# A change to a kernel

A Trainium2 kernel in Tile for eight cores. Each change is traced through the code before it is run; then its result is given, and at the end why.

## The inputs

From the reference program:

~~~python
kernel_name = 'mk_sandwich_d1_jaxref_r4_da796e'
~~~

The reference program's inputs, by name, type and shape, before any split over the cores:

~~~text
L0_attn_x: bfloat16 [8, 512, 512]
L0_attn_w_attn: bfloat16 [512, 1536]
L0_attn_b_attn: bfloat16 [1536]
L0_attn_w_proj: bfloat16 [512, 512]
L0_attn_b_proj: bfloat16 [512]
L0_ffn_w_fc: bfloat16 [2048, 512]
L0_ffn_w_proj: bfloat16 [512, 2048]
~~~

## The kernel

This version passes the check below.

~~~python
from contextlib import ExitStack
from concourse import mybir, bass
from concourse.libnrt import PhysicalAddress, get_dma_mask_from_physical, logical_to_physical_core_id
BF = mybir.dt.bfloat16
F32 = mybir.dt.float32
I32 = mybir.dt.int32
ACT = mybir.ActivationFunctionType
ALU = mybir.AluOpType
AX = mybir.AxisListType
ET = mybir.EngineType
T, E, H, HD, F = 512, 512, 16, 32, 2048
NT = T // 128
NE = E // 128
BUSY = (ET.PE, ET.Activation, ET.DVE, ET.Pool)
GROUPS = [list(range(8))]
ROOT_E = 22.625
V_SCALE = ROOT_E / E ** 0.5
def input_shard_spec():
    a = ("core_a", "core_b", "hbm")
    return {
        "L0_attn_x": (a, None, None),
        "L0_ffn_w_fc": (a, None),
        "L0_ffn_w_proj": (None, a),
    }
def kernel(tc, ins, outs):
    nc = tc.nc
    out = outs[0]
    V, S, G, PE = nc.vector, nc.scalar, nc.gpsimd, nc.tensor
    with ExitStack() as es:
        sb = es.enter_context(tc.sbuf_pool(name="sb", bufs=1))
        wk = es.enter_context(tc.sbuf_pool(name="wk", bufs=3))
        ps = es.enter_context(tc.psum_pool(name="ps", bufs=1))
        xin = ins["L0_attn_x"][0].rearrange("(i p) e -> p i e", p=128)
        wa = ins["L0_attn_w_attn"].rearrange("(c p) (w e) -> p c w e", p=128, w=3)
        x = [sb.tile([128, E], BF, name=f"x{i}") for i in range(NT)]
        wqk = [sb.tile([128, NE, 2, 256], BF, name=f"wqk{k}") for k in range(2)]
        wfc = sb.tile([128, 2, E], BF, name="wfc")
        wpj = sb.tile([128, NE, 256], BF, name="wpj")
        wv = sb.tile([128, NE, E], BF, name="wv")
        wo = sb.tile([128, NE, E], BF, name="wo")
        ba = ins["L0_attn_b_attn"]
        bv = sb.tile([128, E], BF, name="bv")
        nc.sync.dma_start(out=x[0][:], in_=xin[:, 0, :])
        nc.sync.dma_start(out=x[1][:], in_=xin[:, 1, :])
        nc.sync.dma_start(out=wfc[:], in_=ins["L0_ffn_w_fc"].rearrange("(q p) d -> p q d", p=128))
        nc.sync.dma_start(out=wpj[:], in_=ins["L0_ffn_w_proj"].rearrange("(c p) h -> p c h", p=128))
        nc.sync.dma_start(out=wqk[0][:, :, 0, :], in_=wa[:, :, 0, 0:256])
        nc.sync.dma_start(out=wqk[0][:, :, 1, :], in_=wa[:, :, 1, 0:256])
        nc.sync.dma_start(out=wv[:], in_=wa[:, :, 2, :])
        nc.sync.dma_start(out=bv[:], in_=ba[1024:1536].partition_broadcast(128))
        nc.sync.dma_start(out=x[2][:], in_=xin[:, 2, :])
        nc.sync.dma_start(out=x[3][:], in_=xin[:, 3, :])
        nc.sync.dma_start(out=wqk[1][:, :, 0, :], in_=wa[:, :, 0, 256:512])
        nc.sync.dma_start(out=wqk[1][:, :, 1, :], in_=wa[:, :, 1, 256:512])
        nc.sync.dma_start(out=wo[:], in_=ins["L0_attn_w_proj"].rearrange("(c p) e -> p c e", p=128))
        bo = sb.tile([128, E], BF, name="bo")
        nc.sync.dma_start(out=bo[:], in_=ins["L0_attn_b_proj"][:].partition_broadcast(128))
        bqk_r = sb.tile([8, 128], BF, name="bqk_r")
        es.enter_context(tc.manual_schedule(engines={ET.PE, ET.Activation, ET.DVE, ET.Pool}))
        wsrc = sb.tile([128, 128], BF, name="wsrc")
        V.memset(wsrc[:], 0.0)
        ident = sb.tile([128, 128], BF, name="ident")
        G.memset(ident[:], 0.0)
        G.affine_select(ident[:], ident[:], [[-1, 128]], ALU.not_equal, 1.0, base=0, channel_multiplier=1)
        nhalf = sb.tile([128, 8], F32, name="nhalf")
        G.memset(nhalf[:], -0.5)
        eps5 = sb.tile([128, 1], F32, name="eps5")
        G.memset(eps5[:], 1e-5)
        G.dma_start(out=bqk_r[:], in_=ba[0:1024].rearrange("(g p) -> g p", p=128))
        ones_f = sb.tile([128, 128], F32, name="ones_f")
        ones_b = sb.tile([128, 128], BF, name="ones_b")
        vaug = sb.tile([128, NT, H, HD + 1], BF, name="vaug")
        hT = [sb.tile([128, 16, 128], BF, name=f"hT{j}") for j in range(NT)]
        S.activation(nhalf[:, 4:8], nhalf[:, 0:4], ACT.Abs_reciprocal_sqrt)
        warm = ps.tile([128, 512], F32, name="warm", tag="mm", bufs=2)
        def warm_up(n):
            for _ in range(n):
                PE.matmul(warm[:, 0:128], lhsT=wsrc[:], rhs=wsrc[:], start=True, stop=True)
        warm_up(28)
        def rsqrt(dst, src):
            G.tensor_tensor(dst, src, nhalf[:, 0:src.shape[-1]], ALU.pow)
        def rsqrt_plus(dst, src, eps):
            v = wk.tile([128, 1], F32, name="v")
            V.tensor_scalar(v[:], src, eps, None, ALU.add)
            rsqrt(dst, v[:])
        def transpose4(src4, tag="av"):
            t = ps.tile([128, 4, 128], BF, name="tp", tag=tag, bufs=2)
            for c in range(4):
                PE.transpose(t[:, c, :], src4(c), ident[:])
            return t
        xnT = sb.tile([128, NE, T], BF, name="xnT")
        mv = sb.tile([128, NT, 2], F32, name="mv1")
        ve = sb.tile([128, NT], F32, name="ve1")
        r1 = [sb.tile([128, 1], F32, name=f"r1_{k}") for k in range(NT)]
        xsum = sb.tile([128, 2], F32, name="xsum")
        junk = sb.tile([128, 1024], BF, name="junk")
        xn = {}
        def ln_stats(i, act=False):
            st = wk.tile([128, 6], F32, name="st")
            V.bn_stats(st[:], x[i][:])
            V.bn_aggr(mv[:, i, :], st[:])
            if act:
                S.activation(r1[i][:], mv[:, i, 1:2], ACT.Abs_reciprocal_sqrt, bias=eps5[:])
            else:
                rsqrt_plus(r1[i][:], mv[:, i, 1:2], 1e-5)
        def ln_stats_act(i, meanwhile):
            S.activation(junk[:, 0:E], x[i][:], ACT.Copy, accum_out=xsum[:, 0:1])
            meanwhile()
            V.tensor_scalar(mv[:, i, 0:1], xsum[:, 0:1], 1.0 / E, None, ALU.mult)
            V.tensor_scalar(mv[:, i, 1:2], xsum[:, 0:1], -1.0 / E, None, ALU.mult)
            V.scalar_tensor_tensor(ve[:, i:i + 1], mv[:, i, 0:1], mv[:, i, 1:2], eps5[:], ALU.mult, ALU.add)
            S.activation(junk[:, 0:E], x[i][:], ACT.Square, accum_out=xsum[:, 1:2])
            S.activation(r1[i][:], xsum[:, 1:2], ACT.Abs_reciprocal_sqrt, scale=1.0 / E, bias=ve[:, i:i + 1])
        def ln_apply(i):
            xn[i] = wk.tile([128, E], BF, name="xn", bufs=4)
            V.tensor_scalar(xn[i][:], x[i][:], mv[:, i, 0:1], r1[i][:], ALU.subtract, ALU.mult)
        def x_T(i, copy, tag="av"):
            t = transpose4(lambda c: xn[i][:, c * 128:(c + 1) * 128], tag)
            copy(xnT[:, :, i * 128:(i + 1) * 128], t[:])
        def v_proj(i, first=None, tag="mm", between=None):
            p = ps.tile([128, E], F32, name="mm", tag=tag, bufs=2)
            for c in range(NE):
                PE.matmul(p[:], lhsT=xnT[:, c, i * 128:(i + 1) * 128], rhs=wv[:, c, :], start=c == 0, stop=c == NE - 1)
                if c == 2 and between:
                    between()
            if first:
                first()
            V.scalar_tensor_tensor(vaug[:, i, :, 0:HD], p[:].rearrange("p (h d) -> p h d", d=HD), V_SCALE,
                                   bv[:].rearrange("p (h d) -> p h d", d=HD), ALU.mult, ALU.add)
        asum = sb.tile([128, 2], F32, name="asum")
        every_s = sb.tile([128, 8, 2], F32, name="every_s")
        bqk = sb.tile([128, 4, 2], F32, name="bqk")
        w1r = sb.tile([128, NE, 256], BF, name="w1r")
        w2r = sb.tile([128, 2, E], BF, name="w2r")
        def w_transposes(src):
            t = ps.tile([128, 2, 4, 128], BF, name="wt", tag="sc", bufs=2)
            for n in range(2):
                for c in range(4):
                    PE.transpose(t[:, n, c, :], src(n, c), ident[:])
            return t
        qk = [sb.tile([128, 4, 2, 256], BF, name=f"qk{k}") for k in range(2)]
        O = [sb.tile([128, 2, E], BF, name=f"O{j}") for j in range(2)]
        ri_all = sb.tile([128, 8, 2, 4], F32, name="ri_all")
        def qk_proj(half, g, engine=V, between=None, then=None):
            p = ps.tile([128, 2, 256], F32, name="mm", tag="mm", bufs=2)
            for which in range(2):
                w = wqk[g // 2][:, :, which, (g % 2) * 128:(g % 2 + 1) * 128]
                for c in range(NE):
                    PE.matmul(p[:, which, :], lhsT=w[:, c, :], rhs=xnT[:, c, half * 256:half * 256 + 256], start=c == 0, stop=c == NE - 1)
                if which == 0 and between:
                    between()
            if engine is V:
                V.tensor_tensor(qk[half][:, g], p[:], bqk[:, g, :].unsqueeze(2).to_broadcast([128, 2, 256]), ALU.add)
            else:
                for which in range(2):
                    d, b = qk[half][:, g, which], bqk[:, g, which:which + 1]
                    if which and engine != S:
                        if then:
                            then()
                        V.tensor_scalar(d, p[:, which, :], b, None, ALU.add)
                    else:
                        S.activation(d, p[:, which, :], ACT.Identity, bias=b)
        def qk_first(wt1):
            ps_ = [ps.tile([128, 2, 256], F32, name="mm", tag="mm", bufs=2) for _ in range(2)]
            def part(i, *order):
                for g, which in order:
                    for c in range(NE):
                        PE.matmul(ps_[which][:, g, i * 128:i * 128 + 128], lhsT=wqk[0][:, c, which, g * 128:g * 128 + 128],
                                  rhs=xnT[:, c, i * 128:i * 128 + 128], start=c == 0, stop=c == NE - 1)
            part(0, (0, 0), (1, 0), (0, 1), (1, 1))
            part(1, (0, 0), (0, 1), (1, 0), (1, 1))
            tb = ps.tile([128, 8], BF, name="tb", tag="av", bufs=2)
            PE.transpose(tb[:], bqk_r[:], ident[0:8, 0:8])
            V.tensor_copy(w1r[:].rearrange("p c (n o) -> p n c o", n=2), wt1[:])
            V.tensor_copy(bqk[:], tb[:].rearrange("p (w g) -> p g w", w=2))
            for g in range(2):
                S.activation(qk[0][:, g, 0], ps_[0][:, g, :], ACT.Identity, bias=bqk[:, g, 0:1])
                V.tensor_scalar(qk[0][:, g, 1], ps_[1][:, g, :], bqk[:, g, 1:2], None, ALU.add)
            V.tensor_scalar(bv[:], bv[:], V_SCALE, None, ALU.mult)
        with tc.collective(replica_groups=GROUPS, shared_outs=[every_s[:]], sems=1) as cc:
            ln_stats_act(1, lambda: ln_stats(0, True))
            ln_apply(0)
            ln_apply(1)
            G.memset(vaug[:, :, :, HD:HD + 1], ROOT_E)
            G.memset(ones_f[:], 1.0)
            G.memset(ones_b[:], 1.0)
            wt1 = w_transposes(lambda n, c: wfc[:, n, c * 128:(c + 1) * 128])
            x_T(0, V.tensor_copy)
            S.activation(junk[:], wfc[:].rearrange("p c o -> p (c o)"), ACT.Abs, accum_out=asum[:, 0:1])
            S.activation(nhalf[:, 4:8], nhalf[:, 0:4], ACT.Exp)
            wt2 = w_transposes(lambda n, c: wpj[:, c, n * 128:(n + 1) * 128])
            x_T(1, V.tensor_copy)
            V.tensor_copy(w2r[:].rearrange("p n (c o) -> p n c o", c=4), wt2[:])
            S.activation(junk[:], wpj[:].rearrange("p c o -> p (c o)"), ACT.Abs, accum_out=asum[:, 1:2])
            qk_first(wt1)
            cc.remote_dma_broadcast_einops(every_s[:], asum[:], remote_sem=cc.sems[0], repeat="R p f -> S p R f")
            cc.wait_inc(cc.sems[0], 16, acquire=[every_s[:]])
        class Quad:
            def __init__(self, g, half):
                self.g, self.half = g, half
                self.q0 = half * 256
                tiles = [(i, max(self.q0, i * 128)) for i in range(2 * half + 2)]
                self.chunks = [tiles] if half == 0 else [tiles[0:2], tiles[2:4]]
                self.pt = {}
            def scores(self, n):
                g, q0 = self.g, self.q0
                sc = [ps.tile([128, 2, 512], F32, name="sc", tag="sc", bufs=2) for _ in range(2)]
                off = 0
                for i, t0 in self.chunks[n]:
                    w = q0 + 256 - t0
                    for h in range(4):
                        a = 32 * h
                        PE.matmul(sc[h // 2][:, h % 2, off:off + w], lhsT=qk[i // 2][a:a + 32, g, 1, (i % 2) * 128:(i % 2 + 1) * 128],
                                  rhs=qk[self.half][a:a + 32, g, 0, t0 - q0:256], start=True, stop=True, tile_position=(a, 0))
                    off += w
                for pr in range(2):
                    p = wk.tile([128, 2, 512], BF, name="pt", bufs=6)
                    S.activation(p[:, :, 0:off], sc[pr][:, :, 0:off], ACT.Exp)
                    o = 0
                    for i, t0 in self.chunks[n]:
                        self.pt[pr, i] = (p, o, t0)
                        o += q0 + 256 - t0
                    if off < 512:
                        m = p[:].rearrange("p h (c b t) -> p h c b t", c=2, b=2)[:, :, :, 0, :]
                        G.affine_select(m, m, [[0, 2], [0, 2], [1, 128]], ALU.is_ge, 0.0, base=0, channel_multiplier=-1)
            def values(self, out=True):
                g, half = self.g, self.half
                bank = ps.tile([128, 512], F32, name="av", tag="av", bufs=2)
                av = bank[:, 0:8 * HD + 8].rearrange("p (j h d) -> p j h d", j=2, h=4)
                for h in range(4):
                    for jj in range(2):
                        j = 2 * half + jj
                        for i in range(j + 1):
                            p, o, t0 = self.pt[h // 2, i]
                            o += j * 128 - t0
                            PE.matmul(av[:, jj, h, :], lhsT=p[:, h % 2, o:o + 128], rhs=vaug[:, i, 4 * g + h, :], start=i == 0, stop=i == j)
                self.av = av
                if out:
                    self.out()
            def out(self):
                g, half, av = self.g, self.half, self.av
                ri = ri_all[:, half * 4 + g]
                V.reciprocal(ri, av[:, :, :, HD])
                V.tensor_tensor(O[half][:, :, 128 * g:128 * g + 128].rearrange("p j (h d) -> p j h d", d=HD), av[:, :, :, 0:HD],
                                ri.unsqueeze(3).to_broadcast([128, 2, 4, HD]), ALU.mult)
        cnt = sb.tile([128, 1], F32, name="cnt")
        flag = sb.tile([1, 1], I32, name="flag")
        def count_safe():
            lo = wk.tile([128, 64], F32, name="lo", bufs=1)
            f = ri_all[:].rearrange("p u j h -> p (u j h)")
            V.tensor_scalar(lo[:], f, 2.0 ** -60, None, ALU.is_gt)
            V.scalar_tensor_tensor(lo[:], f, 2.0 ** 60, lo[:], ALU.is_lt, ALU.mult, accum_out=cnt[:])
        def set_flag():
            n = ps.tile([1, 1], F32, name="n", tag="av", bufs=2)
            PE.matmul(n[:], lhsT=cnt[:], rhs=ones_f[:, 0:1], start=True, stop=True)
            V.tensor_scalar(flag[:], n[:], 64.0 * 128 - 0.5, None, ALU.is_lt)
        def attention_true_max():
            for h in range(H):
                g, a = h // 4, 32 * (h % 4)
                for half in range(2):
                    av = ps.tile([128, 2, HD + 1], F32, name="av1", tag="sc", bufs=2)
                    for j in (2 * half, 2 * half + 1):
                        w = (j + 1) * 128
                        sc = ps.tile([128, 512], F32, name="sc1", tag="av", bufs=2)
                        for i in range(j + 1):
                            PE.matmul(sc[:, i * 128:(i + 1) * 128], lhsT=qk[half][a:a + 32, g, 0, (j % 2) * 128:(j % 2 + 1) * 128],
                                      rhs=qk[i // 2][a:a + 32, g, 1, (i % 2) * 128:(i % 2 + 1) * 128], start=True, stop=True, tile_position=(a, 0))
                        s = wk.tile([128, E], F32, name="zz", bufs=2)
                        S.mul(s[:, 0:w], sc[:, 0:w], -1.0)
                        G.affine_select(s[:, w - 128:w], s[:, w - 128:w], [[-1, 128]], ALU.is_ge, 3e38, base=0, channel_multiplier=1)
                        nm = wk.tile([128, 1], F32, name="nmu")
                        V.tensor_reduce(nm[:], s[:, 0:w], axis=AX.X, op=ALU.min)
                        p = wk.tile([128, 2, 512], BF, name="pt", bufs=6)
                        S.activation(p[:, 0, 0:w], s[:, 0:w], ACT.Exp, scale=-1.0, bias=nm[:])
                        t = ps.tile([128, 4, 128], BF, name="tp", tag="av", bufs=2)
                        for i in range(j + 1):
                            PE.transpose(t[:, i, :], p[:, 0, i * 128:(i + 1) * 128], ident[:])
                        S.copy(p[:, 1, 0:w], t[:].rearrange("p i t -> p (i t)")[:, 0:w])
                        for i in range(j + 1):
                            PE.matmul(av[:, j % 2, :], lhsT=p[:, 1, i * 128:(i + 1) * 128], rhs=vaug[:, i, h, :], start=i == 0, stop=i == j)
                    ri = wk.tile([128, 2], F32, name="ri")
                    V.reciprocal(ri[:], av[:, :, HD])
                    V.tensor_tensor(O[half][:, :, h * HD:(h + 1) * HD], av[:, :, 0:HD], ri[:].unsqueeze(2).to_broadcast([128, 2, HD]), ALU.mult)
        gam = sb.tile([128, 2], F32, name="gam")
        ig2 = sb.tile([128, 1], F32, name="ig2")
        thr = sb.tile([128, 2], F32, name="thr")
        nthr = sb.tile([128, 2], F32, name="nthr")
        w1m = sb.tile([128, 1024], BF, name="w1m")
        w2m = sb.tile([128, 1024], BF, name="w2m")
        csm = sb.tile([128, 4], F32, name="csm")
        w1T = sb.tile([128, 8, 1024], BF, name="w1T")
        w2T = sb.tile([128, 8, 1024], BF, name="w2T")
        cs8 = sb.tile([128, 8, 4], F32, name="cs8")
        csb = sb.tile([128, E], F32, name="csb")
        tot = sb.tile([128, 2], F32, name="tot")
        def totals():
            V.tensor_reduce(tot[:], every_s[:].rearrange("p r f -> p f r"), axis=AX.X, op=ALU.add)
        def gammas():
            pg = ps.tile([128, 2], F32, name="pg", tag="av", bufs=2)
            PE.matmul(pg[:], lhsT=ones_f[:], rhs=tot[:], start=True, stop=True)
            V.tensor_scalar(gam[:], pg[:], 1.0 / (F * E), None, ALU.mult)
            V.tensor_scalar(thr[:], gam[:], 1e-6, 0.5, ALU.add, ALU.mult)
            V.tensor_scalar(nthr[:], thr[:], -1.0, None, ALU.mult)
        def inv_gamma():
            V.tensor_scalar(ig2[:], gam[:, 1:2], gam[:, 1:2], 1e5, ALU.mult, ALU.mult)
            V.reciprocal(ig2[:], ig2[:])
        lt = sb.tile([128, 1024], BF, name="lt")
        def ternary(k, src, dst):
            f = src[:].rearrange("p c o -> p (c o)")
            V.tensor_scalar(lt[:], f, nthr[:, k:k + 1], None, ALU.is_lt)
            yield
            V.tensor_scalar(dst[:], f, thr[:, k:k + 1], None, ALU.is_gt)
            yield
            V.tensor_tensor(dst[:], dst[:], lt[:], ALU.subtract)
        def my_colsum():
            pc = ps.tile([128, 4], F32, name="pc", tag="av", bufs=2)
            for c in range(4):
                for q in range(2):
                    PE.matmul(pc[:, c:c + 1], lhsT=w2m[:, q * 512 + c * 128:q * 512 + c * 128 + 128], rhs=ones_b[:, 0:1], start=q == 0, stop=q == 1)
            V.tensor_copy(csm[:], pc[:])
        cs = sb.tile([128, 4], F32, name="cs")
        cs_row = nc.dram_tensor("cs_row", (128, 4), F32, kind="Internal")
        def colsum():
            V.tensor_reduce(cs[:], cs8[:].rearrange("p r c -> p c r"), axis=AX.X, op=ALU.add)
            nc.sync.dma_start(out=cs_row[:, :], in_=cs[:])
            nc.sync.dma_start(out=csb[:], in_=cs_row[:, :].rearrange("p c -> (p c)").partition_broadcast(128))
        x1 = [sb.tile([128, E], F32, name=f"x1_{j}") for j in range(NT)]
        nmr = [sb.tile([128, 1], F32, name=f"nmr{j}") for j in range(NT)]
        x2 = [sb.tile([128, E], BF, name=f"x2_{j}") for j in range(NT)]
        oT = [sb.tile([128, NE, 128], BF, name=f"oT{j}") for j in range(NT)]
        x2T = [sb.tile([128, NE, 128], BF, name=f"x2T{j}") for j in range(NT)]
        def stats(src):
            st = wk.tile([128, 6], F32, name="st")
            V.bn_stats(st[:], src)
            m = wk.tile([128, 2], F32, name="m")
            V.bn_aggr(m[:], st[:])
            return m
        pj = {}
        def bridge(j, tag="mm", x2_tag="av", copy=V.tensor_copy):
            t = transpose4(lambda c: O[j // 2][:, j % 2, c * 128:(c + 1) * 128])
            V.tensor_copy(oT[j][:], t[:])
            yield
            if j not in pj:
                pj[j] = ps.tile([128, E], F32, name="mm", tag=tag, bufs=2)
            p = pj[j]
            for c in range(NE):
                PE.matmul(p[:], lhsT=oT[j][:, c, :], rhs=wo[:, c, :], start=c == 0, stop=c == NE - 1)
            yield
            V.tensor_tensor(x1[j][:], p[:], bo[:], ALU.add)
            yield "sum"
            m = stats(x1[j][:])
            r = wk.tile([128, 1], F32, name="r")
            rsqrt_plus(r[:], m[:, 1:2], 1e-5)
            yield
            V.scalar_tensor_tensor(x1[j][:], x1[j][:], r[:], x[j][:], ALU.mult, ALU.add)
            V.scalar_tensor_tensor(nmr[j][:], m[:, 0:1], -1.0, r[:], ALU.mult, ALU.mult)
            yield "residual"
            m = stats(x1[j][:])
            v = wk.tile([128, 1], F32, name="v")
            V.tensor_scalar(v[:], m[:, 1:2], 1.0 + 1e-6, 1e-11, ALU.mult, ALU.add)
            r = wk.tile([128, 1], F32, name="r")
            rsqrt(r[:], v[:])
            yield
            V.tensor_scalar(x2[j][:], x1[j][:], m[:, 0:1], r[:], ALU.subtract, ALU.mult)
            yield
            t = transpose4(lambda c: x2[j][:, c * 128:(c + 1) * 128], x2_tag)
            copy(x2T[j][:], t[:])
            yield
        w1v = w1T[:].rearrange("p r (c q o) -> p r c q o", c=NE, q=2)
        w2v = w2T[:].rearrange("p r (q o) -> p r q o", q=2)
        res = [sb.tile([128, E], BF, name=f"res{j}") for j in range(NT)]
        h2 = {}
        def ffn1_up(j, k0, dst, ks=range(4)):
            for kk in ks:
                k = k0 + kk
                for c in range(NE):
                    PE.matmul(dst[:, kk * 128:(kk + 1) * 128], lhsT=w1v[:, k // 2, c, k % 2, :], rhs=x2T[j][:, c, :], start=c == 0, stop=c == NE - 1)
        def gelu(j, k0, n, src):
            S.activation(hT[j][:, k0:k0 + n, :], src, ACT.Gelu, scale=gam[:, 0:1])
        def ffn1(j, half):
            sc = ps.tile([128, 2, 512], F32, name="sc", tag="sc", bufs=2)
            for q in range(2):
                ffn1_up(j, half * 8 + q * 4, sc[:, q, :])
            gelu(j, half * 8, 8, sc[:].rearrange("p b (k t) -> p (b k) t", t=128))
        def squares(j, halves=(0, 1)):
            if j not in h2:
                h2[j] = wk.tile([128, 16, 128], BF, name="h2", bufs=2)
            for half in halves:
                S.activation(h2[j][:, half * 8:half * 8 + 8, :], hT[j][:, half * 8:half * 8 + 8, :], ACT.Square)
        addends = {}
        pairs = [[sb.tile([128, 2, 128], BF, name=f"pair{j}_{w}") for w in range(2)] for j in range(NT)]
        scratch = {V: junk[:].rearrange("p (n t) -> p n t", t=128), G: w1r[:].rearrange("p c (q t) -> p (c q) t", t=128)}
        def fold(j, w, engine, n=16):
            for _ in fold_steps(j, w, engine, n):
                pass
        def fold_steps(j, w, engine, n=16):
            t = src = (hT, h2)[w][j]
            addends[j, w] = [pairs[j][w][:, k, :] for k in range(2)] + [src[:, k, :] for k in range(n, 16)]
            while n > 2:
                n //= 2
                d = scratch[engine] if n > 2 else pairs[j][w]
                engine.tensor_tensor(d[:, 0:n, :], t[:, 0:n, :], t[:, n:2 * n, :], ALU.add)
                t = d
                yield
        acc = {}
        pre = {}
        def sums(j):
            steps = sums_steps(j)
            next(steps)
            next(steps)
            return steps
        def sums_steps(j):
            gr = []
            for w in range(2):
                parts = addends[j, w]
                gr.append(ps.tile([128, 1], F32, name="gr", tag="av", bufs=2))
                for n, part in enumerate(parts):
                    PE.matmul(gr[w][:], lhsT=part, rhs=ones_b[:, 0:1], start=n == 0, stop=n == len(parts) - 1)
                if w == 0:
                    yield
            g1, g2 = gr
            nmu = wk.tile([128, 1], F32, name="nmu")
            mu2 = wk.tile([128, 1], F32, name="mu2")
            v = wk.tile([128, 1], F32, name="vh")
            e2 = wk.tile([128, 1], F32, name="e2")
            acc[j, 0] = nmu, e2
            yield
            V.tensor_scalar(nmu[:], g1[:], -1.0 / F, None, ALU.mult)
            yield
            V.tensor_scalar(mu2[:], nmu[:], nmu[:], -1e-6, ALU.mult, ALU.add)
            yield
            V.scalar_tensor_tensor(v[:], g2[:], 1.0 / F, mu2[:], ALU.mult, ALU.subtract)
            yield
            V.tensor_scalar(e2[:], v[:], ig2[:], None, ALU.mult)
            yield
        CUT = {NT - 1: [(0, 384), (384, 512)]}
        def product(j, part=None, ks=range(16)):
            cuts = CUT.get(j, [(0, E)])
            if (j, 1) not in acc:
                acc[j, 1] = [ps.tile([128, E], F32, name="mm", tag="mm", bufs=2) for _ in cuts]
            for i, (a, b) in enumerate(cuts):
                if part in (None, i):
                    for k in ks:
                        PE.matmul(acc[j, 1][i][:, 0:b - a], lhsT=hT[j][:, k, :], rhs=w2v[:, k // 2, k % 2, a:b], start=k == 0, stop=k == 15)
        def exact(j):
            S.activation(x1[j][:], x1[j][:], ACT.Identity, bias=nmr[j][:])
        def finish(j, prepare, meanwhile=None):
            next(prepare, None)
            if j == NT - 1:
                for _ in prepare:
                    pass
            nmu, e2 = acc[j, 0]
            cuts = CUT.get(j, [(0, E)])
            z = wk.tile([128, E], F32, name="z", bufs=2)
            st = wk.tile([128, len(cuts), 6], F32, name=f"st{len(cuts)}", bufs=2)
            for i, (a, b) in enumerate(cuts):
                c0, c1 = a // 128, b // 128
                V.scalar_tensor_tensor(z[:, a:b].rearrange("q (c p) -> q c p", p=128), csb[:].rearrange("q (p c) -> q c p", c=4)[:, c0:c1, :], nmu[:],
                                       acc[j, 1][i][:, 0:b - a].rearrange("q (c p) -> q c p", p=128), ALU.mult, ALU.add)
                next(prepare, None)
                next(prepare, None)
                V.bn_stats(st[:, i, :], z[:, a:b])
                next(prepare, None)
            m = wk.tile([128, 2], F32, name="m")
            V.bn_aggr(m[:], st[:])
            g = wk.tile([128, 1], F32, name="g")
            if j < NT - 1:
                rsqrt_plus(g[:], m[:, 1:2], e2[:])
            else:
                S.activation(g[:], m[:, 1:2], ACT.Abs_reciprocal_sqrt, bias=e2[:])
            w = E if j < NT - 1 else E // 2
            for a in range(0, E, w):
                V.tensor_scalar(z[:, a:a + w], z[:, a:a + w], m[:, 0:1], None, ALU.subtract)
                if meanwhile:
                    meanwhile()
                V.scalar_tensor_tensor(res[j][:, a:a + w], z[:, a:a + w], g[:], x1[j][:, a:a + w], ALU.mult, ALU.add)
        A = [Quad(g, 0) for g in range(4)]
        B = [Quad(g, 1) for g in range(4)]
        br = [bridge(0, "mm", "mm", S.copy), bridge(1, "av"), bridge(2), bridge(3)]
        def step(j):
            s = next(br[j])
            if s == "residual" and j < 2 or s == "sum":
                next(br[j])
        ln_stats(2)
        ln_stats(3)
        v_proj(0, tag="av")
        A[0].scores(0)
        ln_apply(2)
        ln_apply(3)
        v_proj(1, tag="av")
        qk_proj(0, 2, S)
        A[1].scores(0)
        qk_proj(0, 3, (S, V), then=lambda: (x_T(2, V.tensor_copy), x_T(3, V.tensor_copy, "mm")))
        A[0].values()
        A[2].scores(0)
        v_proj(2, tag="av")
        A[1].values()
        A[3].scores(0)
        totals()
        qk_proj(1, 0)
        A[2].values()
        gammas()
        tern = ternary(0, w1r, w1m)
        next(tern)
        qk_proj(1, 1, V, lambda: (B[0].scores(0), A[3].values()))
        next(tern)
        v_proj(3, lambda: next(tern, None), between=lambda: (step(0), B[0].scores(1)))
        with tc.collective(replica_groups=GROUPS, shared_outs=[w1T[:], w2T[:], cs8[:]], sems=3) as cc:
            cc.remote_dma_broadcast_einops(w1T[:], w1m[:], remote_sem=cc.sems[0], repeat="R p f -> S p R f")
            cc.wait_inc(cc.sems[0], 16, acquire=[w1T[:]])
            step(1)
            step(0)
            B[1].scores(0)
            step(0)
            B[0].values()
            step(0)
            qk_proj(1, 2, (S, V))
            B[1].scores(1)
            step(1)
            B[2].scores(0)
            step(0)
            step(1)
            qk_proj(1, 3)
            step(0)
            B[1].values()
            B[2].scores(1)
            early = [ps.tile([128, 512], F32, name="mm", tag="mm", bufs=2) for _ in range(2)]
            ffn1_up(0, 0, early[1][:])
            step(1)
            step(1)
            ffn1_up(0, 4, early[0][:], range(1))
            B[3].scores(0)
            B[2].values()
            ffn1_up(0, 4, early[0][:], range(1, 4))
            B[3].scores(1)
            tern = ternary(1, w2r, w2m)
            next(tern)
            next(tern)
            gelu(0, 0, 4, early[1][:].rearrange("p (k t) -> p k t", t=128))
            gelu(0, 4, 4, early[0][:].rearrange("p (k t) -> p k t", t=128))
            late = [ps.tile([128, 512], F32, name="av", tag="av", bufs=2), ps.tile([128, 2, 512], F32, name="sc", tag="sc", bufs=2)[:, 0, :]]
            for q in range(2):
                ffn1_up(0, 8 + 4 * q, late[q][:])
                if q == 0:
                    step(1)
                    next(tern, None)
                    cc.remote_dma_broadcast_einops(w2T[:], w2m[:], remote_sem=cc.sems[1], repeat="R p f -> S p R f")
                gelu(0, 8 + 4 * q, 4, late[q][:].rearrange("p (k t) -> p k t", t=128))
            squares(0)
            up10 = ps.tile([128, 2, 512], F32, name="sc", tag="sc", bufs=2)
            ffn1_up(1, 0, up10[:, 0, :])
            B[3].values()
            ffn1_up(1, 4, up10[:, 1, :], range(3))
            inv_gamma()
            my_colsum()
            step(2)
            step(3)
            ffn1_up(1, 4, up10[:, 1, :], range(3, 4))
            fold(0, 0, G)
            cc.remote_dma_broadcast_einops(cs8[:], csm[:], remote_sem=cc.sems[2], repeat="R p f -> S p R f")
            cc.wait_inc(cc.sems[1], 16, acquire=[w2T[:]])
            cc.wait_inc(cc.sems[2], 16, acquire=[cs8[:]])
        count_safe()
        gelu(1, 0, 8, up10[:].rearrange("p b (k t) -> p (b k) t", t=128))
        f01 = fold_steps(0, 1, V)
        next(f01)
        step(2)
        step(2)
        set_flag()
        for _ in f01:
            pass
        step(3)
        step(2)
        step(3)
        step(2)
        ffn1(1, 1)
        unsafe = nc.values_load(flag[0:1, 0:1], min_val=0, max_val=1, engines=BUSY)
        step(3)
        step(2)
        step(3)
        colsum()
        step(3)
        squares(1)
        product(0)
        with tc.If(unsafe != 0, preferred_fallthrough_block=True):
            attention_true_max()
            pj.clear()
            for j in range(NT):
                for _ in bridge(j, "av"):
                    pass
            for j in range(2):
                ffn1(j, 0)
                ffn1(j, 1)
                squares(j)
                if j == 0:
                    fold(j, 0, V)
                    fold(j, 1, V)
            product(0)
        fold(1, 0, G)
        for j in range(NT):
            exact(j)
        product(1, ks=range(9))
        sum0 = sums(0)
        product(1, ks=range(9, 12))
        for _ in sum0:
            pass
        step(2)
        step(3)
        product(1, ks=range(12, 16))
        fold(1, 1, V)
        every = [sb.tile([128, 8, E], BF, name=f"every{j}") for j in range(NT)]
        ov = out.rearrange("b (j p) e -> p b j e", p=128)
        pieces = [(j, 0, E) for j in range(NT - 1)] + [(NT - 1, 0, E // 2), (NT - 1, E // 2, E)]
        with tc.collective(replica_groups=GROUPS, shared_outs=[e[:] for e in every], sems=len(pieces)) as cc:
            def send(n):
                todo = pieces[n:] if n == NT - 1 else pieces[n:n + 1]
                for arm in tc.SwitchCoreId([ET.Pool, ET.SP]):
                    rank = arm.logical % 8
                    chip = arm.logical - rank
                    phys = [logical_to_physical_core_id(chip + k, arm.node_id_4, trn_type="TRN2") for k in range(8)]
                    masks = [get_dma_mask_from_physical(phys[k], phys[0]) for k in range(8)]
                    if rank:
                        pa = PhysicalAddress.from_phys(phys[0], node_id=arm.node_id_4)
                        for k, (j, c0, c1) in enumerate(todo, n):
                            cc.remote_dma(every[j][:, rank, c0:c1], res[j][:, c0:c1], remote_sem=cc.sems[k], pid=pa.pnc, routing_id=pa.rid,
                                          dma_engine_mask=masks[rank])
                    else:
                        if n == 0:
                            cc.wait_entry_barrier(synchronizes=[every[j][:] for j in range(NT)])
                        j = todo[0][0]
                        nc.sync.dma_start(out=ov[:, 0, j, :], in_=res[j][:])
                        for k, (j, c0, c1) in enumerate(todo, n):
                            cc.wait_inc(cc.sems[k], sum(bin(m).count("1") for m in masks[1:]), acquire=[every[j][:, :, c0:c1]])
                            nc.sync.dma_start(out=ov[:, 1:8, j, c0:c1], in_=every[j][:, 1:8, c0:c1])
            finish(0, sum0)
            send(0)
            ffn1(2, 0)
            squares(2, [0])
            ffn1(2, 1)
            squares(2, [1])
            fold(2, 0, G)
            sum1 = sums(1)
            product(2)
            finish(1, sum1, lambda: fold(2, 1, V))
            send(1)
            ffn1(3, 0)
            squares(3, [0])
            sum2 = sums(2)
            ffn1(3, 1)
            fold(3, 0, G, 8)
            squares(3, [1])
            S.activation(nmr[0][:], ones_f[:, 0:1], ACT.Abs_reciprocal_sqrt)
            finish(2, sum2, lambda: fold(3, 1, V, 8))
            send(2)
            product(3, 0, range(8))
            sum3 = sums_steps(3)
            next(sum3)
            product(3, 0, range(8, 12))
            next(sum3)
            product(3, 0, range(12, 16))
            product(3, 1)
            finish(3, sum3)
            send(3)
~~~

## The check

Each version is built for the chip and then run in the instruction-level simulator with its race detector on. The run must end, and the outputs must be finite and agree with the reference within bounds. A version can fail by a data race, a semaphore race, a deadlock, NaN or inf, wrong values, a read of memory that it has not written, or a refusal by the build. The simulator fills memory that was never written with NaN and refuses most reads of bytes that still belong to an earlier tile. Tile gives a tile its slot at its first write; tiles of one tag take their slots in the order in which the code first writes them, while other ready work may be reordered; a deadlock over slots is found when the kernel is built. The race detector takes semaphore waits and drains, with what follows from them, as order. Queue order serves between TensorE's matmuls and transposes, except in the row-tile case below; on another engine it does not order a compute instruction's write after an earlier compute instruction's read, whatever the distance. It also counts as data races, when nothing orders them, two engines on one PSUM bank and 32-partition quadrant, reads included; two matmuls from different row tiles of one tiling mode into one bank and quadrant; and two Pool instructions in which different Q7 cores both read or both write the same 16 partitions, the cores being counted from each operand's start partition. A wait on an engine's compute instruction covers its earlier compute instructions. Most reads of SBUF or PSUM bytes last written under another tensor's name are refused, padding included.

## Change 1, to the kernel above

~~~diff
--- before.py
+++ after.py
@@ -468,12 +468,15 @@
                 rsqrt_plus(g[:], m[:, 1:2], e2[:])
             else:
                 S.activation(g[:], m[:, 1:2], ACT.Abs_reciprocal_sqrt, bias=e2[:])
-            w = E if j < NT - 1 else E // 2
-            for a in range(0, E, w):
-                V.tensor_scalar(z[:, a:a + w], z[:, a:a + w], m[:, 0:1], None, ALU.subtract)
+            if j < NT - 1:
+                parts = [(V, 0, E)]
+            else:
+                parts = [(G, 160, 256), (V, 0, 160), (V, 256, 512)]
+            for engine, a, b in parts:
+                engine.tensor_scalar(z[:, a:b], z[:, a:b], m[:, 0:1], None, ALU.subtract)
                 if meanwhile:
                     meanwhile()
-                V.scalar_tensor_tensor(res[j][:, a:a + w], z[:, a:a + w], g[:], x1[j][:, a:a + w], ALU.mult, ALU.add)
+                engine.scalar_tensor_tensor(res[j][:, a:b], z[:, a:b], g[:], x1[j][:, a:b], ALU.mult if j < NT - 1 else ALU.mult, ALU.add)
         A = [Quad(g, 0) for g in range(4)]
         B = [Quad(g, 1) for g in range(4)]
         br = [bridge(0, "mm", "mm", S.copy), bridge(1, "av"), bridge(2), bridge(3)]
~~~

### Trace

1. The diff has one hunk, inside `finish`.
   - `w` and its column loop are replaced by a `parts` list of (engine, a, b).
   - For j < 3 the list holds V on 0:512. For j = 3 it holds G on 160:256, then V on 0:160, then V on 256:512.
   - The subtract and the multiply-add go to `engine`.
   - `ALU.mult if j < NT - 1 else ALU.mult` gives mult either way.
   - Buffers touched are `z`, `m`, `g`, `x1[j]` and `res[j]`. No PSUM bank, tag, semaphore or tile shape changes.

2. Loop by hand for j = 0, 1, 2. The old code had w = 512, hence one trip at a = 0. The new code has one trip over 0:512 on V. `meanwhile()` still runs once between the two instructions: `fold(2, 1, V)` at j = 1 and `fold(3, 1, V, 8)` at j = 2. The emitted instructions are identical.

3. Loop for j = 3. The old trips were 0:256 and 256:512. The new column sets are [160,256), [0,160) and [256,512), of 96 + 160 + 256 = 512 columns. No column is missed and none is done twice, so every byte of `res[3]` that `send(3)` takes is written. `finish(3, sum3)` passes no `meanwhile`, so nothing is multiplied by the three trips.

4. Are the operands legal on Pool?
   - `z` is a `wk` tile, F32, in SBUF. `m[:, 0:1]` and `g[:]` are [128,1] F32 from `wk`. `x1[3]` is F32 and `res[3]` is BF, both from `sb`.
   - None is in PSUM. The PSUM read, `acc[j, 1][i]`, stays in the earlier `V.scalar_tensor_tensor`, so the Trainium skill's PSUM page, which bars GpSimd from PSUM, is not offended.
   - All operands start at partition 0, and columns 160 and 256 are element-aligned.
   - Pool already runs `G.tensor_tensor` and `G.affine_select`. The Trainium skill does not say whether the scalar-tensor-tensor form exists there. The skill's GPSIMD page describes elementwise work on this engine as slower, not as refused, which leaves a small residual doubt.

5. Who writes the Pool operands before Pool reads them?
   - `z` is written by V in two cuts, 0:384 and 384:512, then read by `V.bn_stats`.
   - `m` is written by `V.bn_aggr(m[:], st[:])`.
   - `g` comes from `S.activation(g[:], m[:, 1:2], ACT.Abs_reciprocal_sqrt, bias=e2[:])`.
   - `x1[3]` was last written by `S.activation` in `exact(3)`.
   - Each is a tracked tile under the same name, and Tile derives the cross-engine waits from tile accesses. `manual_schedule` fixes engine order; the kernel already relies on derived waits there, for example V to G to V through `rsqrt_plus`.

6. Does Pool's in-place write of `z[:, 160:256]` race with V?
   - V's `bn_stats` reads columns 0:384, which include these. `bn_aggr` follows it on V and consumes `st`, and Pool needs `m` from `bn_aggr`. A wait on that V instruction covers the earlier ones, so the read has finished.
   - V's later subtracts touch 0:160 and 256:512, disjoint from Pool's bytes. In `res[3]` the byte ranges are 320:512 for Pool against 0:320 and 512:1024 for V, again disjoint.

7. Do the two Pool instructions order between themselves? The second reads the `z` that the first wrote. Both start at partition 0, so each Q7 core touches only its own 16 partitions. The skill's GPSIMD warning concerns partitions written by a different core, which does not occur here. The same-engine dependency is tracked too.

8. Does `send(3)` see both writers?
   - Piece 3 is `res[3][:, 0:256]`, now made by V (0:160) and G (160:256). Piece 4 is 256:512, made by V alone.
   - `cc.remote_dma(every[j][:, rank, c0:c1], res[j][:, c0:c1], ...)` comes after `finish(3, sum3)` in the code, so both producers lie before it and the tile read collects a wait on each.
   - Rank 0's `nc.sync.dma_start(out=ov[:, 0, j, :], in_=res[j][:])` likewise needs both. Being issued from Pool would not order the DMA after the write; the tracked dependency does.

9. Could Pool stall in a cycle? Ahead of the new instructions Pool holds the earlier folds and the arm of `send(2)`. On rank 0 a wait in that arm would need only piece 2 from the other ranks, and in this collective those ranks need rank 0 only for the entry barrier. G's inputs come from V and S, and neither waits on anything later on Pool. No new tile is allocated, so slots are unchanged. The chain ends.

10. Values: the same two operations per element, (z − m) then × g + x1, with F32 inputs and a bf16 result. Rounding differences, if any, stay at bf16 scale. DVE and Pool may contend for the shared port, which costs time only.

11. Weighing: no race, hang or missing write was found. The riskiest new access is Pool's in-place write of `z[:, 160:256]` after V's statistics read. It is closed by the dependence on `V.bn_aggr(m[:], st[:])`. The remaining doubt is a build refusal of the Pool scalar-tensor-tensor. The forecast is a pass.

Verdict before the run: it passes the check (chance of passing: 82 in 100).

### Result

The version was refused by the build.

~~~text
ValueError: I-5231: Engine Pool is invalid for TensorScalarPtr instruction. Must be DVE. A scalar_tensor_tensor runs only on the Vector engine (DVE), and the compiler refuses the program. Use nc.vector.scalar_tensor_tensor
~~~

## Trying a fix

The message, I-5231, says that a `scalar_tensor_tensor` runs only on DVE and that the build refuses it on Pool; steps 4 and 11 left this as a doubt. For j = 3 the first entry of `parts` is `(G, 160, 256)`, so the changed line `engine.scalar_tensor_tensor(res[j][:, a:b], ...)` issues that form on Pool. The other entries, and the single one for j < 3, name V. A repair has to give Pool's 96 columns the same multiply by `g` and add of `x1[3]` in forms that Pool takes. Sending the line back to V would also build, but would give up half of the offload. A `tensor_scalar` multiply in place in `z`, then a `tensor_tensor` add into `res[3]`, keeps both steps on Pool. No other printed line issues the form on Pool.

~~~diff
--- before.py
+++ after.py
@@ -477,5 +477,9 @@
                 if meanwhile:
                     meanwhile()
-                engine.scalar_tensor_tensor(res[j][:, a:b], z[:, a:b], g[:], x1[j][:, a:b], ALU.mult if j < NT - 1 else ALU.mult, ALU.add)
+                if engine is G:
+                    G.tensor_scalar(z[:, a:b], z[:, a:b], g[:], None, ALU.mult)
+                    G.tensor_tensor(res[j][:, a:b], z[:, a:b], x1[j][:, a:b], ALU.add)
+                else:
+                    V.scalar_tensor_tensor(res[j][:, a:b], z[:, a:b], g[:], x1[j][:, a:b], ALU.mult, ALU.add)
         A = [Quad(g, 0) for g in range(4)]
         B = [Quad(g, 1) for g in range(4)]
~~~

Pool no longer receives the refused form. Its chain is subtract, multiply and add, all from partition 0 and in tracked SBUF tiles, so Tile supplies the waits and no Q7 core meets another's partitions. No tile or semaphore is added. The values stay (z - m) * g + x1. The main risk is that the refusal, which names `TensorScalarPtr`, also covers a Pool `tensor_scalar` with a per-partition scalar; the message names only `scalar_tensor_tensor`, so a pass is the likelier result. Chance of passing: 86 in 100.

The patched version passed the check.

The pass confirms that the build takes a Pool `tensor_scalar` with a per-partition scalar, so the forecast's main risk did not come about, and that the split form stays within the check; the patched version was not run on a chip. The patch cures the fault and keeps all 96 columns on Pool. It gives up the single multiply-add instruction there, so Pool runs three instructions where the change set out two. Calling `V.scalar_tensor_tensor` on those columns would be another place to mend.

## Why change 1 failed

The deciding rule comes from the message: a scalar_tensor_tensor runs only on the Vector engine. It is a rule about the instruction form, so operands and column ranges play no part. Before the change the line called `V.scalar_tensor_tensor` for each j, which protected it. The `engine.tensor_scalar` just before it is not at fault: the patched version keeps it on Pool and builds.

The build refused the version, so there is no program.

The trace in hindsight. Step 4 went wrong. It asked the right question, then let "describes elementwise work on this engine as slower, not as refused" carry the verdict. A page that ranks speed does not establish that an instruction exists on that engine. Memory, dtype and alignment were checked in its place.

The printed code gave a strong hint. Every `scalar_tensor_tensor` in the passing kernel is called on V, while G is given only `memset`, `affine_select`, `tensor_tensor` and `dma_start`. `fold_steps` takes an engine as an argument, but uses it only for `tensor_tensor`. That pattern suggests a limit without proving one: `tensor_scalar` is also absent from G there, yet the patched version runs it on Pool. Step 11 named this refusal as the remaining doubt, yet weighed it too lightly.

Step 9 also treats the `cc.wait_inc` in the `send(2)` arm as a possible hold on Pool. By default it executes nothing, and later users of the acquired buffer wait. The conclusion of no cycle there is unaffected.

To carry over. When a change moves an instruction to another engine, check that the very instruction form is allowed there before checking its operands. A scalar_tensor_tensor moved from V to any other engine is refused whatever its memory, dtype or columns.
